# A change to a kernel

A Trainium2 kernel in Tile for eight cores. Each change is traced through the code before it is run; then its result is given, and at the end why.

## The inputs

From the reference program:

~~~python
kernel_name = 'mk_metaformer_d1_conv_nchw512_r4_e4b340'
~~~

The reference program's inputs, by name, type and shape, before any split over the cores:

~~~text
x: bfloat16 [16, 128, 32, 32]
L0_conv_Wq: bfloat16 [8, 128, 16]
L0_conv_Wk: bfloat16 [8, 128, 16]
L0_conv_Wv: bfloat16 [8, 128, 16]
L0_conv_Wproj: bfloat16 [128, 128]
L0_conv_bproj: bfloat16 [128]
L0_ffn_w_gating: bfloat16 [128, 16]
L0_ffn_w1: bfloat16 [16, 128, 512]
L0_ffn_w2: bfloat16 [16, 512, 128]
~~~

## The kernel

This version passes the check below. Parts that the changes do not touch are left out, as marked.

~~~python
import numpy as np
import concourse.bass as bass
from concourse import mybir
F32 = mybir.dt.float32
BF = mybir.dt.bfloat16
U32 = mybir.dt.uint32
ALU = mybir.AluOpType
ACTF = mybir.ActivationFunctionType
AX = mybir.AxisListType
def input_shard_spec():
    return {"x": (("core_a", "core_b", "hbm"), None, None, None)}
def _consts():
    import ml_dtypes
    k = np.arange(128)
    ident = np.eye(128)
    upper = (k[:, None] < k[None, :]).astype(np.float32)
    ones = np.ones((128, 128))
    sel = (k[:, None] == 32 * (k[None, :] // 32) + 16).astype(np.float32)
    cb = np.concatenate([ident, upper, ones, sel], axis=1).astype(ml_dtypes.bfloat16)
    ebase = np.tile(128.0 * np.arange(16)[None, :] + 8192.0, (128, 1))
    kb = (k % 32 == 16).astype(np.float32)[:, None]
    mhalf = np.full((128, 8), -0.5)
    cf = np.concatenate([ebase, kb, mhalf, k[:, None]], axis=1).astype(np.float32)
    return cb, cf
def kernel(tc, ins, outs):
    nc = tc.nc
    out = outs[0]
    x = ins["x"]
    cbn, cfn = _consts()
    cb_d = nc.inline_tensor(cbn, name="cbn")
    cf_d = nc.inline_tensor(cfn, name="cfn")
    from contextlib import ExitStack
    with ExitStack() as es:
        cp = es.enter_context(tc.sbuf_pool(name="const", bufs=1))
        bp = es.enter_context(tc.sbuf_pool(name="batch", bufs=2))
        pp = es.enter_context(tc.sbuf_pool(name="pexp", bufs=6))
        wp = es.enter_context(tc.sbuf_pool(name="work", bufs=2))
        dp = es.enter_context(tc.tile_pool(name="dram", bufs=1, space=bass.MemoryType.DRAM))
        psS = es.enter_context(tc.psum_pool(name="psS", bufs=3))
        psO = es.enter_context(tc.psum_pool(name="psO", bufs=1))
        psM = es.enter_context(tc.psum_pool(name="psM", bufs=1))
        X = [bp.tile([128, 1024], BF, name="X") for _ in range(2)]
        cb = cp.tile([128, 512], BF, name="cb")
        cf = cp.tile([128, 26], F32, name="cf")
        wst = cp.tile([128, 3, 8, 16], BF, name="wst")
        wqk = cp.tile([128, 2, 8, 32], BF, name="wqk")
        wpr = cp.tile([128, 2, 128], BF, name="wpr")
        wgb = cp.tile([128, 16], BF, name="wgb")
        w1 = cp.tile([128, 16, 512], BF, name="w1")
        w2 = cp.tile([128, 16, 4, 128], BF, name="w2")
        wgf = cp.tile([128, 16], F32, name="wgf")
        wgc = cp.tile([128, 16], F32, name="wgc")
        spin = cp.tile([128, 512], BF, name="spin")
# ... lines 54 to 56 left out
        for hh in range(2):
            nc.sync.dma_start(out=X[0][:, hh * 512:(hh + 1) * 512], in_=x[0].rearrange("c h w -> c (h w)")[:, hh * 512:(hh + 1) * 512])
        nc.scalar.dma_start(out=cb[:], in_=cb_d[:])
        for i, n in enumerate(("L0_conv_Wq", "L0_conv_Wk", "L0_conv_Wv")):
            (nc.scalar, nc.sync, nc.sync)[i].dma_start(out=wst[:, i], in_=ins[n].rearrange("h c d -> c h d"))
        nc.scalar.dma_start(out=cf[:], in_=cf_d[:])
        nc.sync.dma_start(out=X[1][:], in_=x[1].rearrange("c h w -> c (h w)"))
        nc.sync.dma_start(out=wgb[:], in_=ins["L0_ffn_w_gating"][:, :])
        for hg in range(2):
            for h in range(4):
                r = (hg * 4 + h) * 16
                nc.sync.dma_start(out=wpr[32 * h:32 * h + 16, hg, :], in_=ins["L0_conv_Wproj"][r:r + 16, :])
        nc.sync.dma_start(out=wpr[16:17, 0, :], in_=ins["L0_conv_bproj"][None, :])
        ident, upper, ones, sel = (cb[:, i * 128:(i + 1) * 128] for i in range(4))
        ebase, kb, mhalf, pidx = cf[:, 0:16], cf[:, 16:17], cf[:, 17:25], cf[:, 25:26]
        nc.gpsimd.tensor_copy(wqk[:, :, :, 0:16], wst[:, 0:2])
        nc.gpsimd.tensor_copy(wgf[:], wgb[:])
        nc.scalar.preload_act_table_set("natural_log_exp_and_others")
        def late_loads(after):
            for hh in range(2):
                d = nc.sync.dma_start(out=w1[:, hh * 8:hh * 8 + 8], in_=ins["L0_ffn_w1"][hh * 8:hh * 8 + 8].rearrange("e d h -> d e h"))
                tc.add_manual_dep(d.ins, after.ins.name, mybir.DependencyInfo(mybir.DependencyClass.Sync, mybir.DependencyReason.DATA), reason="late")
            for hh in range(2):
                d = nc.sync.dma_start(out=w2[:, hh * 8:hh * 8 + 8], in_=ins["L0_ffn_w2"][hh * 8:hh * 8 + 8].rearrange("e (p t) d -> p e t d", t=4))
                tc.add_manual_dep(d.ins, after.ins.name, mybir.DependencyInfo(mybir.DependencyClass.Sync, mybir.DependencyReason.DATA), reason="late")
        vaug = []
        for b in range(2):
            va = bp.tile([128, 8, 8, 32], BF, name="vaug")
            (nc.vector if b == 0 else nc.gpsimd).memset(va[:, :, :, 16:32], 1.0)
            vaug.append(va)
        wide = [True]
        used = [False]
        unit = [0]
        WARM = 256
        def warm(t, n):
            while n > 0:
                nc.tensor.matmul(t[:, 0:min(n, 512)], lhsT=spin[:, 0:128], rhs=spin[:, 0:min(n, 512)], start=True, stop=True)
                n -= 512
        def mtile(shape, dt, spin=WARM):
            n = 1
            for v in shape[1:]:
                n *= v
            if wide[0]:
                t = psS.tile([128, 2048 if dt == BF else 1024], dt, name="s")
            else:
                t = psM.tile([128, 512], F32, name="m")
                used[0] = True
                unit[0] += 1
                warm(t, spin)
                if dt == BF:
                    t = t[:].bitcast(BF)
            ap = t[:, 0:n]
            if len(shape) == 3:
                ap = ap.rearrange("p (a b) -> p a b", a=shape[1])
            elif len(shape) == 4:
                ap = ap.rearrange("p (a b c) -> p a b c", a=shape[1], b=shape[2])
            return ap
        qT, kT, XT = [None, None], [None, None], [None, None]
        def rstd_of(mv, n, eps, name, use_act):
            ve = wp.tile([128, n], F32, name=name + "_ve")
            nc.vector.tensor_scalar(out=ve[:], in0=mv, scalar1=eps, scalar2=None, op0=ALU.add)
            rs = wp.tile([128, n], F32, name=name + "_rs")
            if use_act:
                nc.scalar.activation(out=rs[:], in_=ve[:], func=ACTF.Ln)
                nc.scalar.activation(out=rs[:], in_=rs[:], func=ACTF.Exp, scale=-0.5)
            else:
                nc.gpsimd.tensor_tensor(out=rs[:], in0=ve[:], in1=mhalf[:, 0:n], op=ALU.pow)
            return rs
        def prologue(b, fresh=True):
            if fresh:
                XT[b] = bp.tile([128, 8, 128], BF, name="XT")
                qT[b] = bp.tile([128, 2, 1024], BF, name="qT")
                kT[b] = bp.tile([128, 2, 1024], BF, name="kT")
            w = wide[0]
            nj = 8
            for j0 in range(0, 8, nj):
                tp = mtile([128, nj * 128], BF)
                for j in range(nj):
                    nc.tensor.transpose(tp[:, j * 128:(j + 1) * 128], X[b][:, (j0 + j) * 128:(j0 + j + 1) * 128], ident)
                nc.vector.tensor_copy(XT[b][:, j0:j0 + nj].rearrange("p j c -> p (j c)"), tp)
                yield 0.7, 0
            st = wp.tile([128, 8, 6], F32, name="st")
            mv = wp.tile([128, 8, 2], F32, name="mv")
# ... lines 140 to 145 left out
            xs = bp.tile([128, 8, 128], BF, name="xs")
# ... lines 147 to 151 left out
            for hg in range(2):
                for which in range(2):
                    for c in range(0, 1024, cw):
# ... lines 155 to 158 left out
                        if which == 0:
                            nc.vector.tensor_scalar(out=qT[b][:, hg, c:c + cw], in0=ps, scalar1=0.25, scalar2=None, op0=ALU.mult)
                        elif w:
                            nc.scalar.activation(out=kT[b][:, hg, c:c + cw], in_=ps, func=ACTF.Identity, bias=kb)
                        else:
                            nc.vector.tensor_scalar(out=kT[b][:, hg, c:c + cw], in0=ps, scalar1=kb, scalar2=None, op0=ALU.add)
                        yield 0.7, 0
            nv = 4
            for jj in range(0, 8, nv):
                ps = mtile([128, nv, 128], F32)
                for j in range(nv):
                    nc.tensor.matmul(ps[:, j], lhsT=xs[:, jj + j, :], rhs=wst[:, 2].rearrange("p h d -> p (h d)"), start=True, stop=True)
                nc.vector.tensor_copy(vaug[b][:, jj:jj + nv, :, 0:16], ps.rearrange("p j (h d) -> p j h d", h=8))
                yield 0.65, 0
        def qk(b, xsf, which, hg, c, act=False):
            ps = mtile([128, 512], F32)
            nc.tensor.matmul(ps, lhsT=wqk[:, which, hg * 4:hg * 4 + 4, :].rearrange("p h d -> p (h d)"), rhs=xsf[:, c:c + 512], start=True, stop=True)
            if which == 0:
                nc.vector.tensor_scalar(out=qT[b][:, hg, c:c + 512], in0=ps, scalar1=0.25, scalar2=None, op0=ALU.mult)
            elif act:
                nc.scalar.activation(out=kT[b][:, hg, c:c + 512], in_=ps, func=ACTF.Identity, bias=kb)
            else:
                nc.vector.tensor_scalar(out=kT[b][:, hg, c:c + 512], in0=ps, scalar1=kb, scalar2=None, op0=ALU.add)
        def vproj(b, xs, jj):
            ps = mtile([128, 4, 128], F32)
            for j in range(4):
                nc.tensor.matmul(ps[:, j], lhsT=xs[:, jj + j, :], rhs=wst[:, 2].rearrange("p h d -> p (h d)"), start=True, stop=True)
            nc.vector.tensor_copy(vaug[b][:, jj:jj + 4, :, 0:16], ps.rearrange("p j (h d) -> p j h d", h=8))
        def first_batch():
            XT[0] = bp.tile([128, 8, 128], BF, name="XT")
            qT[0] = bp.tile([128, 2, 1024], BF, name="qT")
            kT[0] = bp.tile([128, 2, 1024], BF, name="kT")
            xs = bp.tile([128, 8, 128], BF, name="xs")
            xsf = xs[:].rearrange("p j c -> p (j c)")
            st = wp.tile([128, 8, 6], F32, name="st")
            mv = wp.tile([128, 8, 2], F32, name="mv")
# ... lines 195 to 207 left out
            def stats(h):
                for j in range(4 * h, 4 * h + 4):
                    nc.vector.bn_stats(out=st[:, j, :], in_=XT[0][:, j, :])
                for j in range(4 * h, 4 * h + 4):
                    nc.vector.bn_aggr(out=mv[:, j, :], in_=st[:, j, :])
                return rstd_of(mv[:, 4 * h:4 * h + 4, 1], 4, 1e-6, "p%d" % h, h == 0)
            def scaled(h, rs):
                for j in range(4):
                    nc.vector.tensor_scalar(out=xs[:, 4 * h + j, :], in0=XT[0][:, 4 * h + j, :], scalar1=mv[:, 4 * h + j, 0:1], scalar2=rs[:, j:j + 1], op0=ALU.subtract, op1=ALU.mult)
# ... lines 217 to 222 left out
            def rest():
# ... lines 224 to 237 left out
                yield 0.3, 0
            return rest()
        On = {}
        rden = cp.tile([128, 8, 16], F32, name="rden")
        x1T, x1c, tn, lg, mv2, rs2 = {}, {}, {}, {}, {}, {}
        def norm_o(b, tcn, hg, osb):
            o = wp.tile([128, 512], BF, name="On%d" % hg)
# ... lines 245 to 250 left out
            rx = wp.tile([128, 16, 32], BF, name="rcx")
            (nc.vector if wide[0] else nc.gpsimd).tensor_copy(rx[:], rs_.unsqueeze(2).to_broadcast([128, 16, 32]))
            yield 0.2, 0 if wide[0] else 3
            den = mtile([128, 512], F32)
            for j in range(4):
# ... lines 256 to 258 left out
        def post(b, tcn, fresh=True):
            if tcn == 0 and fresh:
                x1T[b] = bp.tile([128, 8, 128], F32, name="x1T")
                x1c[b] = bp.tile([128, 1024], F32, name="x1c")
                tn[b] = bp.tile([128, 8, 128], BF, name="tn")
                lg[b] = bp.tile([128, 8, 16], F32, name="lg")
                mv2[b] = bp.tile([128, 8, 2], F32, name="mv2")
                rs2[b] = bp.tile([128, 8], F32, name="rs2")
            o = [On[b, tcn, 0], On[b, tcn, 1]]
            j0 = tcn * 4
            nj = 4
            for ja in range(0, 4, nj):
                pa = mtile([128, nj * 128], F32)
                for hg in range(2):
                    nc.tensor.matmul(pa, lhsT=wpr[:, hg, :], rhs=o[hg][:, ja * 128:(ja + nj) * 128], start=(hg == 0), stop=(hg == 1))
                nc.vector.tensor_tensor(out=x1T[b][:, j0 + ja:j0 + ja + nj, :].rearrange("p j c -> p (j c)"), in0=pa, in1=XT[b][:, j0 + ja:j0 + ja + nj, :].rearrange("p j c -> p (j c)"), op=ALU.add)
                yield 0.7, 0
            for ja in range(0, 4, nj):
                pb = mtile([128, nj, 128], F32)
                for j in range(nj):
                    for hg in range(2):
                        nc.tensor.matmul(pb[:, j, :], lhsT=o[hg][:, (ja + j) * 128:(ja + j + 1) * 128], rhs=wpr[:, hg, :], start=(hg == 0), stop=(hg == 1))
                nc.vector.tensor_tensor(out=x1c[b][:, (j0 + ja) * 128:(j0 + ja + nj) * 128], in0=pb.rearrange("p j c -> p (j c)"), in1=X[b][:, (j0 + ja) * 128:(j0 + ja + nj) * 128], op=ALU.add)
                yield 0.7, 0
            st = wp.tile([128, 4, 6], F32, name="st2")
            for j in range(4):
                nc.vector.bn_stats(out=st[:, j, :], in_=x1T[b][:, j0 + j, :])
                nc.vector.bn_aggr(out=mv2[b][:, j0 + j, :], in_=st[:, j, :])
                yield 0.35, 0
            rs = rstd_of(mv2[b][:, j0:j0 + 4, 1], 4, 1e-5, "q", wide[0])
            (nc.vector if wide[0] else nc.gpsimd).tensor_copy(rs2[b][:, j0:j0 + 4], rs[:])
            pl = mtile([128, 4, 16], F32, 512)
            for j in range(4):
                nc.tensor.matmul(pl[:, j, :], lhsT=x1c[b][:, (j0 + j) * 128:(j0 + j + 1) * 128], rhs=wgc[:], start=True, stop=True)
            nc.vector.tensor_copy(lg[b][:, j0:j0 + 4, :], pl)
            yield 0.7, 1
            for j in range(j0, j0 + 4):
                nc.vector.tensor_scalar(out=tn[b][:, j, :], in0=x1T[b][:, j, :], scalar1=mv2[b][:, j, 0:1], scalar2=rs[:, j - j0:j - j0 + 1], op0=ALU.subtract, op1=ALU.mult)
                yield 0.2, 0
        def bc(ap, shape):
            return ap.unsqueeze(len(shape) - 1).to_broadcast(shape)
        sync_data = mybir.DependencyInfo(mybir.DependencyClass.Sync, mybir.DependencyReason.DATA)
        ixs, xrs, fin, ntot = {}, {}, {}, {}
        pcs, cts, last_tg = {}, {}, [None]
        def gate(u):
            b, j0 = u // 2, (u % 2) * 4
            S3 = [128, 4, 16]
            S4 = [128, 4, 2, 16]
            v, g = nc.vector, nc.gpsimd
            e_ = v if u == 3 else g
            l2 = lg[b][:, j0:j0 + 4, :]
            rs = rs2[b][:, j0:j0 + 4]
            m1 = wp.tile([128, 4], F32, name="m1")
            v.tensor_reduce(out=m1[:], in_=l2, axis=AX.X, op=ALU.max)
            d = wp.tile(S3, F32, name="gd")
            v.tensor_tensor(out=d[:], in0=l2, in1=bc(m1[:], S3), op=ALU.subtract)
            mk = wp.tile(S4, BF, name="mk")
            v.tensor_scalar(out=mk[:, :, 0, :], in0=d[:], scalar1=0.0, scalar2=None, op0=ALU.is_ge)
            d2 = wp.tile(S3, F32, name="gd2")
            v.scalar_tensor_tensor(out=d2[:], in0=mk[:, :, 0, :], scalar=-1e30, in1=d[:], op0=ALU.mult, op1=ALU.add)
            yield 0.6, 0
            m2 = wp.tile([128, 4], F32, name="m2")
            v.tensor_reduce(out=m2[:], in_=d2[:], axis=AX.X, op=ALU.max)
            v.tensor_tensor(out=mk[:, :, 1, :], in0=d2[:], in1=bc(m2[:], S3), op=ALU.is_ge)
            dr = wp.tile(S3, F32, name="gdr")
            e_.tensor_tensor(out=dr[:], in0=d[:], in1=bc(rs, S3), op=ALU.mult)
            m2r = wp.tile([128, 4], F32, name="m2r")
            e_.tensor_tensor(out=m2r[:], in0=m2[:], in1=rs, op=ALU.mult)
            yield 0.3, 1
            ee = wp.tile(S3, F32, name="gee")
            nc.scalar.activation(out=ee[:], in_=dr[:], func=ACTF.Exp)
            e2 = wp.tile([128, 4], F32, name="e2")
# ... lines 331 to 333 left out
            nc.tensor.matmul(pos[:, 0:4, :], lhsT=upper, rhs=v8, start=True, stop=False, skip_group_check=True)
            for j in range(4):
                nc.tensor.matmul(pos[:, j + 1:5, :], lhsT=ones, rhs=v8[:, j, :].unsqueeze(1).to_broadcast([128, 4 - j, 32]), start=False, stop=(j == 3), skip_group_check=True)
            pv = wp.tile([128, 5, 2, 16], F32, name="pv")
            v.tensor_copy(pv[:].rearrange("p j k e -> p j (k e)"), pos)
            yield 0.3, 1
            nt = cp.tile([128, 16], F32, name="nt%d" % u)
            ntot[u] = nt
            e_.tensor_tensor(out=nt[:], in0=pv[:, 4, 0, :], in1=pv[:, 4, 1, :], op=ALU.add)
            q = wp.tile(S4, F32, name="ixa")
            v.tensor_tensor(out=q[:, :, 1, :], in0=pv[:, 0:4, 1, :], in1=pv[:, 4, 0, :].unsqueeze(1).to_broadcast(S3), op=ALU.add)
            v.tensor_copy(q[:, :, 0, :], pv[:, 0:4, 0, :])
            if u >= 2:
                sm = wp.tile(S4, F32, name="ixb")
                v.scalar_tensor_tensor(out=sm[:], in0=q[:], scalar=1.0, in1=mk[:], op0=ALU.add, op1=ALU.mult)
                pc = cp.tile([128, 16, 4], BF, name="pc%d" % u)
                v.scalar_tensor_tensor(out=pc[:].rearrange("p e j -> p j e"), in0=sm[:, :, 0, :], scalar=-1.0, in1=sm[:, :, 1, :], op0=ALU.add, op1=ALU.add)
                pcs[u] = pc
                add(onehot(u), True, None, ("h", u))
            qo = wp.tile(S4, F32, name="ixb")
            v.tensor_scalar(out=qo[:], in0=q[:], scalar1=127.5, scalar2=1e6, op0=ALU.is_ge, op1=ALU.mult)
            v.tensor_tensor(out=q[:], in0=q[:], in1=qo[:], op=ALU.add)
            v.tensor_tensor(out=q[:], in0=q[:], in1=ebase.unsqueeze(1).to_broadcast([128, 8, 16]).rearrange("p (j k) e -> p j k e", k=2), op=ALU.add)
            v.tensor_tensor(out=q[:], in0=q[:], in1=mk[:], op=ALU.mult)
            yield 0.8, 0
            ixf = wp.tile([128, 4, 2], F32, name="ixf")
            v.tensor_reduce(out=ixf[:], in_=q[:], axis=AX.X, op=ALU.add)
            ix = cp.tile([128, 4, 2], U32, name="ix%d" % u)
            ixs[u] = ix
            none = wp.tile([128, 4, 2], F32, name="ixn")
            v.tensor_scalar(out=none[:], in0=ixf[:], scalar1=0.0, scalar2=1e6, op0=ALU.is_equal, op1=ALU.mult)
            v.scalar_tensor_tensor(out=ixf[:], in0=ixf[:], scalar=-8192.0, in1=none[:], op0=ALU.add, op1=ALU.add)
            v.tensor_scalar(out=ix[:], in0=ixf[:], scalar1=2048.0, scalar2=None, op0=ALU.min)
            z = wp.tile([128, 4], F32, name="z")
            v.tensor_reduce(out=z[:], in_=ee[:], axis=AX.X, op=ALU.add)
            dn = wp.tile([128, 4], F32, name="dn")
            v.scalar_tensor_tensor(out=dn[:], in0=z[:], scalar=1e-9, in1=e2[:], op0=ALU.mult, op1=ALU.add)
            v.tensor_scalar(out=dn[:], in0=dn[:], scalar1=1.0, scalar2=None, op0=ALU.add)
            gg = wp.tile([128, 2, 4], F32, name="gg")
# ... lines 373 to 377 left out
            for j in range(4):
                for k in range(2):
                    tg = wp.tile([128, 128], BF, name="tg", bufs=8)
                    last_tg[0] = v.tensor_scalar(out=tg[:], in0=tn[b][:, j0 + j, :], scalar1=gg[:, k, j:j + 1], scalar2=None, op0=ALU.mult)
                    dd = g.indirect_dma_start(out=xi_d[:, :], out_offset=bass.IndirectOffsetOnAxis(ap=ix[:, j, k:k + 1], axis=0), in_=tg[:], in_offset=None, bounds_check=2047, oob_is_err=False)
                    for q in scs:
                        tc.declare_no_dep(dd.ins, q.ins, reason="scatters write distinct rows")
                    scs.append(dd)
                yield 0.2, 1
            if u == 3:
# ... lines 388 to 390 left out
            xr = wp.tile([128, 16, 128], BF, name="xr")
            xrs[u] = xr
            for hh in range(2):
                dd = nc.sync.dma_start(out=xr[:, hh * 8:hh * 8 + 8, :], in_=xi_d[hh * 1024:hh * 1024 + 1024, :].rearrange("(e p) d -> p e d", p=128))
                for q in scs:
                    tc.add_manual_dep(dd.ins, q.ins.name, sync_data, reason="scattered rows")
            yield 0, 4
        chain = [False]
        progress = [0]
        alt = [0]
        def on_act():
            alt[0] += 1
            return wide[0] and (alt[0] % 3 > 0 if chain[0] else alt[0] % 2 > 0)
        def evac_copy(o, i):
            if on_act():
                nc.scalar.activation(out=o, in_=i, func=ACTF.Copy)
            else:
                nc.vector.tensor_copy(o, i)
        def experts(u):
            v = nc.vector
            eo_d = eo_ds.get(u)
            xr = xrs[u]
            xg = wp.tile([128, 16, 128], BF, name="xg")
            for eq in range(4):
                ps = mtile([128, 512], BF)
                for q in range(4):
                    nc.tensor.transpose(ps[:, q * 128:(q + 1) * 128], xr[:, 4 * eq + q, :], ident)
                evac_copy(xg[:, 4 * eq:4 * eq + 4, :].rearrange("p i c -> p (i c)"), ps)
                yield 0.4, 0
            hTs = {}
            ne = 2 if wide[0] else 1
            def w1_part(eq):
                for e in range(4 * eq, 4 * eq + 4, ne):
                    if e % 2 == 0:
                        hT = wp.tile([128, 2, 4, 128], BF, name="hT", bufs=4)
                    ph = mtile([128, ne * 4, 128], F32)
                    for i in range(ne):
                        hTs[e + i] = hT[:, (e + i) % 2]
                        for h in range(4):
                            nc.tensor.matmul(ph[:, 4 * i + h, :], lhsT=w1[:, e + i].rearrange("p (c t) -> p t c", t=4)[:, h, :], rhs=xg[:, e + i, :], start=True, stop=True)
                    hf = hT[:, e % 2:e % 2 + ne].rearrange("p i h c -> p (i h) c")
                    if on_act():
                        nc.scalar.activation(out=hf, in_=ph, func=ACTF.Relu)
                    else:
                        v.tensor_scalar(out=hf, in0=ph, scalar1=0.0, scalar2=None, op0=ALU.max)
                    progress[0] += u == 3
                    yield 0.7, 0
            def w2_part(eq):
                po = mtile([128, 4, 128], F32)
                for i in range(4):
                    for h in range(4):
                        nc.tensor.matmul(po[:, i, :], lhsT=hTs[4 * eq + i][:, h, :], rhs=w2[:, 4 * eq + i, h, :], start=(h == 0), stop=(h == 3))
                    if i < 3 and not wide[0]:
                        yield 0.3, 0, True
                eo = wp.tile([128, 4, 128], BF, name="eo")
                if wide[0]:
                    nc.scalar.activation(out=eo[:], in_=po, func=ACTF.Copy)
                else:
                    nc.vector.tensor_copy(eo[:], po)
                if u >= 2:
                    for i in range(4):
                        pend.append((eq, i, eo))
                    progress[0] += u == 3
                    yield 0.7, 0
                    return
                (nc.scalar if wide[0] else nc.sync).dma_start(out=eo_d[eq * 512:(eq + 1) * 512, :].rearrange("(q p) d -> p q d", p=128), in_=eo[:])
                yield 0.7, 0
            pend = []
            accs = []
            def drain():
                if pend and not accs:
                    assert wide[0]
                    accs.append(psO.tile([128, 512], F32, name="o"))
                while pend:
                    acc = accs[0]
                    eq, i, eo = pend.pop(0)
                    nc.tensor.matmul(acc[:], lhsT=eo[:, i, :], rhs=cts[u][eq][:, i * 512:(i + 1) * 512], start=(eq == 0 and i == 0), stop=(eq == 3 and i == 3))
            for eq in range(5):
                if eq < 4:
                    if wide[0]:
                        ne = 2
                    yield from w1_part(eq)
                    drain()
                if eq > 0:
                    yield from w2_part(eq - 1)
            if u >= 2:
                drain()
                if u == 3:
                    finish_last(accs[0])
                else:
                    nc.vector.tensor_tensor(out=fin[2][:, 0:512], in0=accs[0][:], in1=x1c[1][:, 0:512], op=ALU.add)
        def onehot(u):
            if u == 3:
                cts[u] = [t[:].rearrange("p a b -> p (a b)") for t in (qT[0], kT[0], qT[1], kT[1])]
            else:
                cts[u] = [cp.tile([128, 2048], BF, name="ct%d" % q)[:] for q in range(4)]
            ps = mtile([128, 128], BF, 512)
            nc.tensor.transpose(ps[0:64, :], pcs[u][:].rearrange("p e j -> p (e j)"), ident)
            pT = cp.tile([64, 128], BF, name="pT%d" % u)
            nc.vector.tensor_copy(pT[:], ps[0:64, :])
            yield 0.4, 0
            nc.sync.dma_start(out=pc_ds[u][:, :], in_=pT[:])
            for q in range(4):
                nc.sync.dma_start(out=cts[u][q], in_=pc_ds[u][q * 16:(q + 1) * 16, :].rearrange("a b -> (a b)").unsqueeze(0).to_broadcast([128, 2048]))
            yield 0, 3
            for q in range(4):
                nc.vector.tensor_scalar(out=cts[u][q], in0=cts[u][q], scalar1=pidx, scalar2=None, op0=ALU.is_equal)
                yield 0.6, 0
        def finish_last(acc):
            parts = [fin[3][:, c * 256:(c + 1) * 256] for c in range(2)]
            every = [everys[1][:, :, c * 256:(c + 1) * 256] for c in range(2)]
            for c in range(2):
                nc.vector.tensor_tensor(out=parts[c], in0=acc[:, c * 256:(c + 1) * 256], in1=x1c[1][:, 512 + c * 256:768 + c * 256], op=ALU.add)
            with tc.collective(replica_groups=[list(range(8))], shared_outs=every, sems=2) as cc:
                for c in range(2):
                    cc.remote_dma_broadcast_einops(every[c], parts[c], remote_sem=cc.sems[c], repeat="R p f -> S p R f")
                for c in range(2):
                    cc.wait_inc(cc.sems[c], 16, acquire=[every[c]])
            for c in range(2):
                (nc.sync, nc.scalar)[c].dma_start(out=out.rearrange("(r b) c h w -> b c r (h w)", b=2)[1][:, :, 512 + c * 256:768 + c * 256], in_=every[c])
        def combine(u):
            b, j0 = u // 2, (u % 2) * 4
            ix = ixs[u]
            G = wp.tile([128, 4, 2, 128], BF, name="G")
            for j in range(4):
                for k in range(2):
                    nc.gpsimd.indirect_dma_start(out=G[:, j, k, :], out_offset=None, in_=eo_ds[u][:], in_offset=bass.IndirectOffsetOnAxis(ap=ix[:, j, k:k + 1], axis=0), bounds_check=2175, oob_is_err=False)
                yield 0, 1
            yield 0, (12 if u == 0 else 1)
            while u and progress[0] < 3:
                yield 0, 1
            pf = mtile([128, 4, 128], F32)
            for j in range(4):
                for k in range(2):
                    nc.tensor.matmul(pf[:, j, :], lhsT=G[:, j, k, :], rhs=ident, start=(k == 0), stop=(k == 1))
            nc.vector.tensor_tensor(out=fin[u][:, 0:512], in0=pf.rearrange("p j c -> p (j c)"), in1=x1c[b][:, j0 * 128:(j0 + 4) * 128], op=ALU.add)
        def exact_attention(b, tcn):
            v = nc.vector
            o = [wp.tile([128, 512], BF, name="On%d" % hg) for hg in range(2)]
            for j in range(4):
                tok = slice((tcn * 4 + j) * 128, (tcn * 4 + j + 1) * 128)
                U = psO.tile([128, 512], F32, name="o")
                for h in range(8):
                    hg, r = h // 4, slice(32 * (h % 4), 32 * (h % 4) + 32)
                    sc = mtile([128, 2, 512], F32)
                    for c in range(2):
                        nc.tensor.matmul(sc[:, c, :], lhsT=qT[b][r, hg, tok], rhs=kT[b][r, hg, c * 512:(c + 1) * 512], start=True, stop=True)
                    m = wp.tile([128, 1], F32, name="xm")
                    v.tensor_reduce(out=m[:], in_=sc, axis=AX.XY, op=ALU.max)
                    v.tensor_scalar(out=m[:], in0=m[:], scalar1=-1.0, scalar2=None, op0=ALU.mult)
                    p = pp.tile([128, 2, 512], BF, name="P")
# ... lines 542 to 545 left out
                    pt = pp.tile([128, 2, 512], BF, name="P")
                    v.tensor_copy(pt[:].rearrange("p a b -> p (a b)"), tp)
                    for s in range(8):
                        nc.tensor.matmul(U[:, h * 32:(h + 1) * 32], lhsT=pt[:, s // 4, (s % 4) * 128:(s % 4 + 1) * 128], rhs=vaug[b][:, s, h, :], start=(s == 0), stop=(s == 7))
                u3 = U[:, 0:256].rearrange("p (h d) -> p h d", h=8)
                rd = wp.tile([128, 8], F32, name="xr8")
                v.reciprocal(rd[:], u3[:, :, 16])
                ot = wp.tile([128, 16, 32], BF, name="rcx")
# ... lines 554 to 560 left out
        def exact_moe(b):
# ... lines 562 to 566 left out
            m1 = fp.tile([128, 8], F32, name="fm1", bufs=1)
            v.tensor_reduce(out=m1[:], in_=l2[:], axis=AX.X, op=ALU.max)
            d = fp.tile(S3, F32, name="fd", bufs=1)
            v.tensor_tensor(out=d[:], in0=l2[:], in1=bc(m1[:], S3), op=ALU.subtract)
            mk = fp.tile(S4, BF, name="fmk", bufs=1)
            v.tensor_scalar(out=mk[:, :, 0, :], in0=d[:], scalar1=0.0, scalar2=None, op0=ALU.is_ge)
            d2 = fp.tile(S3, F32, name="fd2", bufs=1)
            rank = fp.tile([128, 16], F32, name="frk", bufs=1)
            v.tensor_scalar(out=rank[:], in0=ebase, scalar1=-1.0 / 128, scalar2=81.0, op0=ALU.mult, op1=ALU.add)
            def first(k):
                w = fp.tile(S3, F32, name="fw", bufs=1)
                t = fp.tile([128, 8], F32, name="fwm", bufs=1)
                v.tensor_tensor(out=w[:], in0=mk[:, :, k, :], in1=rank[:].unsqueeze(1).to_broadcast(S3), op=ALU.mult)
                v.tensor_reduce(out=t[:], in_=w[:], axis=AX.X, op=ALU.max)
                v.tensor_tensor(out=mk[:, :, k, :], in0=w[:], in1=bc(t[:], S3), op=ALU.is_equal)
            first(0)
            v.scalar_tensor_tensor(out=d2[:], in0=mk[:, :, 0, :], scalar=-1e30, in1=d[:], op0=ALU.mult, op1=ALU.add)
            m2 = fp.tile([128, 8], F32, name="fm2", bufs=1)
# ... lines 585 to 601 left out
            pv = fp.tile([128, 9, 2, 16], F32, name="fpv", bufs=1)
# ... lines 603 to 617 left out
            for e in range(16):
                for c in range(2):
                    hT = zbig[:].rearrange("p (a q) c -> p a (q c)", a=4)
                    for h in range(0, 4, 2):
                        ph = mtile([128, 2, 512], F32)
# ... lines 623 to 634 left out
            for j in range(8):
                nc.tensor.transpose(tp[:, j * 128:(j + 1) * 128], ab[:, j, :], ident)
            v.tensor_tensor(out=x1c[b][:], in0=tp, in1=x1c[b][:], op=ALU.add)
        LIMIT = 128.5
        bad = cp.tile([128, 4], F32, name="bad")
        def suspect(col, us, ds):
            v = nc.vector
            t = wp.tile([128, 4], F32, name="sus")
            for i, u in enumerate(us):
                dd = v.tensor_reduce(out=t[:, 0:1], in_=ntot[u][:], axis=AX.X, op=ALU.max)
                if u == 3:
                    tc.add_manual_dep(dd.ins, last_tg[0].ins.name, sync_data, reason="behind the scatters' rows")
# ... lines 647 to 659 left out
        def width(u):
            return 516 if u == 1 else 512
        everys = {}
        for u in range(4):
            fin[u] = cp.tile([128, width(u)], BF, name="fin%d" % u)
        def send(u):
# ... lines 666 to 668 left out
            elif u not in everys:
                everys[u] = cp.tile([128, 8, width(u)], BF, name="every%d" % u)
            every = everys[u][:, :, 0:width(u)]
            with tc.collective(replica_groups=[list(range(8))], shared_outs=[every], sems=1) as cc:
                (recv,) = cc.sems
                cc.remote_dma_broadcast_einops(every, fin[u][:], remote_sem=recv, repeat="R p f -> S p R f")
                cc.wait_inc(recv, 16, acquire=[every])
            def store():
                nc.sync.dma_start(out=out.rearrange("(r b) c h w -> b c r (h w)", b=2)[b][:, :, c:c + 512], in_=every[:, :, 0:512])
            return store
        def deliver(u):
            store = send(u)
            yield 0, 8
            while u == 0 and progress[0] < 1:
                yield 0, 1
            store()
            if u == 1:
                m = wp.tile([128, 1], F32, name="mxr")
                nc.vector.tensor_reduce(out=m[:], in_=everys[1][:, :, 512], axis=AX.X, op=ALU.max)
                nc.vector.tensor_scalar(out=fl[:], in0=m[:], scalar1=0.5, scalar2=None, op0=ALU.is_ge)
            yield 0, 0
        rest0 = first_batch()
        zbig = pp.tile([128, 16, 128], BF, name="zbig", bufs=1)
        nc.gpsimd.memset(zbig[:], 0.0)
        xi_ds, eo_ds = {}, {}
        pc_ds = {u: dp.tile([64, 128], BF, name="pc%d" % u) for u in (2, 3)}
        for u in range(2):
            eo_ds[u] = dp.tile([2176, 128], BF, name="eo%d" % u)
            nc.sync.dma_start(out=eo_ds[u][2048:2176, :], in_=zbig[:, 0, :])
        for u in range(4):
            xi_ds[u] = dp.tile([2048, 128], BF, name="xi%d" % u)
            nc.sync.dma_start(out=xi_ds[u][:, :].rearrange("(q p) d -> p q d", p=128), in_=zbig[:])
        onesf = cp.tile([128, 128], F32, name="onesf")
        nc.gpsimd.memset(onesf[:], 1.0 / 128)
        blocks = [(b, t, hg, s, h) for b in range(2) for t in range(2) for hg in range(2) for s in range(8) for h in range(4)]
        groups = [blocks[i:i + 2] for i in range(0, len(blocks), 2)]
        P = {}
        O = {}
        def emit_S(g):
            ps = psS.tile([128, 2, 512], F32, name="s")
            for i, (b, t, hg, s, h) in enumerate(groups[g]):
                nc.tensor.matmul(ps[:, i, :], lhsT=kT[b][32 * h:32 * h + 32, hg, s * 128:(s + 1) * 128], rhs=qT[b][32 * h:32 * h + 32, hg, t * 512:(t + 1) * 512], start=True, stop=True)
            n = len(groups[g])
            p = pp.tile([128, 2, 512], BF, name="P")
            a = nc.scalar.activation(out=p[:, 0:n, :], in_=ps[:, 0:n, :], func=ACTF.Exp)
            if g == 4:
                late_loads(a)
            P[g] = p
        def emit_AV(g):
            p = P.pop(g)
            for i, (b, t, hg, s, h) in enumerate(groups[g]):
                if s == 0 and h == 0:
                    O[b, t, hg] = psO.tile([128, 512], F32, name="o")
                o = O[b, t, hg]
                nc.tensor.matmul(o[32 * h:32 * h + 32, :], lhsT=vaug[b][:, s, hg * 4 + h, :], rhs=p[:, i, :], start=(s == 0), stop=(s == 7))
                if s == 7 and h == 3:
                    osb = wp.tile([128, 512], BF, name="osb")
                    nc.vector.tensor_copy(osb[:], O.pop((b, t, hg))[:])
                    add(norm_o(b, t, hg, osb), True, None, 2 * b + t)
                    if hg == 1:
                        add(post(b, t), True, lambda u=2 * b + t: [(gate(u), True, lambda: [(experts(u), False, lambda: after_experts(u))], u)], 2 * b + t)
        guarded = [False]
        unsent = []
        def after_experts(u):
            if u == 3:
                return []
            if u == 2:
                return after_combine(u)
            return [(combine(u), True, lambda: after_combine(u), ("c", u))]
        def after_combine(u):
            if guarded[0]:
                return [(deliver(u), True, None, ("c", u))]
            unsent.append(u)
            return []
        fl = cp.tile([128, 1], U32, name="fl")
        def flags():
            yield 0, 5
            v = nc.vector
            suspect(2, [3], slice(6, 8))
            bb = wp.tile([128, 4], BF, name="badb")
# ... lines 749 to 751 left out
            for c in range(512, 516):
                v.tensor_reduce(out=fin[1][:, c:c + 1], in_=pt, axis=AX.X, op=ALU.max)
            yield 0, 0
            guarded[0] = True
            for u in unsent:
                add(deliver(u), True, None, ("c", u))
        def redo():
            v = nc.vector
            for b in range(2):
                v.memset(vaug[b][:], 1.0)
                for _ in prologue(b, False):
                    pass
# ... lines 764 to 768 left out
                for c in range(2):
                    u = 2 * b + c
                    v.tensor_copy(fin[u][:, 0:512], x1c[b][:, c * 512:(c + 1) * 512])
                    send(u)()
        gens = []
        now = [0]
        debt = [0.0]
        def add(gen, front_, then=None, key=None):
            (gens.insert(nfront(), [gen, now[0] + 1, True, then, key]) if front_ else gens.append([gen, now[0], False, then, key]))
        def nfront():
            return sum(1 for q in gens if q[2])
        def pump(budget):
            now[0] += 1
            debt[0] = max(debt[0] - budget, -budget)
            while debt[0] < 0:
                for q in ([hold[0]] if hold[0] else list(gens)):
                    blocked = q[2] and any(r[2] and r[4] == q[4] for r in gens[:gens.index(q)])
                    if q[1] <= now[0] and not blocked:
                        used[0] = False
                        try:
# ... lines 789 to 797 left out
                        q[1] = now[0] + dl
                        if (used[0] and c > 0.3) or hold[0]:
                            return
                        break
                else:
                    return
        def tail_step():
            now[0] += 1
            for front_ in (True, False):
                for q in list(gens):
                    if q[2] != front_ or (hold[0] and hold[0] is not q and not front_):
                        continue
                    if q[2] and any(r[2] and r[4] == q[4] for r in gens[:gens.index(q)]):
                        continue
                    if q[1] > now[0]:
# ... lines 813 to 821 left out
                    if hold[0] is q:
                        hold[0] = None
                    if not front_:
                        break
        hold = [None]
        add(rest0, True, None, "p0")
        add(prologue(1), False)
        ng = len(groups)
        wide[0] = False
        with tc.manual_schedule(engines={mybir.EngineType.PE}):
            emit_S(0)
            emit_S(1)
            emit_S(2)
            for g in range(0, ng, 2):
# ... lines 836 to 840 left out
                pump(1.7)
                if not unit[0] and not hold[0]:
                    mtile([128, 512], F32, 512)
                if g > 0:
# ... lines 845 to 851 left out
            emit_AV(ng - 1)
        wide[0] = True
        chain[0] = True
        suspect(0, [0, 1, 2], slice(0, 6))
        with tc.manual_schedule(engines={mybir.EngineType.PE}):
            while gens:
                tail_step()
        with tc.If(nc.values_load(fl[0:1, 0:1], min_val=0, max_val=1)):
            redo()
~~~

## The check

Each version is built for the chip and then run in the instruction-level simulator with its race detector on. The run must end, and the outputs must be finite and agree with the reference within bounds. A version can fail by a data race, a semaphore race, a deadlock, NaN or inf, wrong values, a read of memory that it has not written, or a refusal by the build. The simulator fills memory that was never written with NaN and refuses most reads of bytes that still belong to an earlier tile. Tile gives a tile its slot at its first write; tiles of one tag take their slots in the order in which the code first writes them, while other ready work may be reordered; a deadlock over slots is found when the kernel is built.

## Change 1, to the kernel above

~~~diff
--- before.py
+++ after.py
@@ -343,7 +343,7 @@
             q = wp.tile(S4, F32, name="ixa")
             v.tensor_tensor(out=q[:, :, 1, :], in0=pv[:, 0:4, 1, :], in1=pv[:, 4, 0, :].unsqueeze(1).to_broadcast(S3), op=ALU.add)
             v.tensor_copy(q[:, :, 0, :], pv[:, 0:4, 0, :])
-            if u >= 2:
+            if u >= 1:
                 sm = wp.tile(S4, F32, name="ixb")
                 v.scalar_tensor_tensor(out=sm[:], in0=q[:], scalar=1.0, in1=mk[:], op0=ALU.add, op1=ALU.mult)
                 pc = cp.tile([128, 16, 4], BF, name="pc%d" % u)
@@ -409,6 +409,7 @@
         def experts(u):
             v = nc.vector
             eo_d = eo_ds.get(u)
+            b, j0 = u // 2, (u % 2) * 4
             xr = xrs[u]
             xg = wp.tile([128, 16, 128], BF, name="xg")
             for eq in range(4):
@@ -442,12 +443,12 @@
                         nc.tensor.matmul(po[:, i, :], lhsT=hTs[4 * eq + i][:, h, :], rhs=w2[:, 4 * eq + i, h, :], start=(h == 0), stop=(h == 3))
                     if i < 3 and not wide[0]:
                         yield 0.3, 0, True
-                eo = wp.tile([128, 4, 128], BF, name="eo")
+                eo = wp.tile([128, 4, 128], BF, name="eo", bufs=8)
                 if wide[0]:
                     nc.scalar.activation(out=eo[:], in_=po, func=ACTF.Copy)
                 else:
                     nc.vector.tensor_copy(eo[:], po)
-                if u >= 2:
+                if u >= 1:
                     for i in range(4):
                         pend.append((eq, i, eo))
                     progress[0] += u == 3
@@ -458,9 +459,10 @@
             pend = []
             accs = []
             def drain():
+                if not wide[0]:
+                    return
                 if pend and not accs:
-                    assert wide[0]
-                    accs.append(psO.tile([128, 512], F32, name="o"))
+                    accs.append(psO.tile([128, 512], F32, name="o") if u == 2 else psM.tile([128, 512], F32, name="m"))
                 while pend:
                     acc = accs[0]
                     eq, i, eo = pend.pop(0)
@@ -473,28 +475,36 @@
                     drain()
                 if eq > 0:
                     yield from w2_part(eq - 1)
-            if u >= 2:
+            if u >= 1:
+                while not wide[0]:
+                    yield 0, 1
                 drain()
                 if u == 3:
                     finish_last(accs[0])
                 else:
-                    nc.vector.tensor_tensor(out=fin[2][:, 0:512], in0=accs[0][:], in1=x1c[1][:, 0:512], op=ALU.add)
+                    nc.vector.tensor_tensor(out=fin[u][:, 0:512], in0=accs[0][:], in1=x1c[b][:, j0 * 128:(j0 + 4) * 128], op=ALU.add)
         def onehot(u):
             if u == 3:
                 cts[u] = [t[:].rearrange("p a b -> p (a b)") for t in (qT[0], kT[0], qT[1], kT[1])]
             else:
-                cts[u] = [cp.tile([128, 2048], BF, name="ct%d" % q)[:] for q in range(4)]
+                cts[u] = [cp.tile([128, 2048], BF, name="ct%d_%d" % (u, q))[:] for q in range(4)]
             ps = mtile([128, 128], BF, 512)
             nc.tensor.transpose(ps[0:64, :], pcs[u][:].rearrange("p e j -> p (e j)"), ident)
             pT = cp.tile([64, 128], BF, name="pT%d" % u)
             nc.vector.tensor_copy(pT[:], ps[0:64, :])
+            nc.sync.dma_start(out=pc_ds[u][:, :], in_=pT[:])
             yield 0.4, 0
-            nc.sync.dma_start(out=pc_ds[u][:, :], in_=pT[:])
+            while u not in xrs:
+                yield 0, 1
             for q in range(4):
                 nc.sync.dma_start(out=cts[u][q], in_=pc_ds[u][q * 16:(q + 1) * 16, :].rearrange("a b -> (a b)").unsqueeze(0).to_broadcast([128, 2048]))
             yield 0, 3
+            while u == 2 and 3 not in xrs:
+                yield 0, 1
             for q in range(4):
-                nc.vector.tensor_scalar(out=cts[u][q], in0=cts[u][q], scalar1=pidx, scalar2=None, op0=ALU.is_equal)
+                dd = nc.vector.tensor_scalar(out=cts[u][q], in0=cts[u][q], scalar1=pidx, scalar2=None, op0=ALU.is_equal)
+                if u == 2:
+                    tc.add_manual_dep(dd.ins, last_tg[0].ins.name, sync_data, reason="behind the scatters' rows")
                 yield 0.6, 0
         def finish_last(acc):
             parts = [fin[3][:, c * 256:(c + 1) * 256] for c in range(2)]
@@ -517,8 +527,6 @@
                     nc.gpsimd.indirect_dma_start(out=G[:, j, k, :], out_offset=None, in_=eo_ds[u][:], in_offset=bass.IndirectOffsetOnAxis(ap=ix[:, j, k:k + 1], axis=0), bounds_check=2175, oob_is_err=False)
                 yield 0, 1
             yield 0, (12 if u == 0 else 1)
-            while u and progress[0] < 3:
-                yield 0, 1
             pf = mtile([128, 4, 128], F32)
             for j in range(4):
                 for k in range(2):
@@ -691,8 +699,8 @@
         zbig = pp.tile([128, 16, 128], BF, name="zbig", bufs=1)
         nc.gpsimd.memset(zbig[:], 0.0)
         xi_ds, eo_ds = {}, {}
-        pc_ds = {u: dp.tile([64, 128], BF, name="pc%d" % u) for u in (2, 3)}
-        for u in range(2):
+        pc_ds = {u: dp.tile([64, 128], BF, name="pc%d" % u) for u in (1, 2, 3)}
+        for u in range(1):
             eo_ds[u] = dp.tile([2176, 128], BF, name="eo%d" % u)
             nc.sync.dma_start(out=eo_ds[u][2048:2176, :], in_=zbig[:, 0, :])
         for u in range(4):
@@ -732,7 +740,7 @@
         def after_experts(u):
             if u == 3:
                 return []
-            if u == 2:
+            if u > 0:
                 return after_combine(u)
             return [(combine(u), True, lambda: after_combine(u), ("c", u))]
         def after_combine(u):
~~~

### Trace

1. Hunks in order.
 - `gate`: `if u >= 1` brings `sm`, a const tile `pc1`, `pcs[1]` and `add(onehot(1), ...)` to unit 1.
 - `experts`: adds `b, j0`. Tag `eo` goes from the pool's 2 slots to `bufs=8`. `u >= 1` now queues on `pend` instead of storing to `eo_d`.
 - `drain`: returns while narrow. The accumulator is psO `o` for unit 2, otherwise psM `m`.
 - End of `experts`: units 1 to 3 idle until wide; the sum goes to `fin[u]` from `x1c[b]`.
 - `onehot`: const tiles named `"ct%d_%d" % (u, q)`, an earlier store of `pT`, waits on `xrs`, and a manual dependency for u == 2.
 - `combine`: the `progress` wait is removed.
 - DRAM: `pc_ds` gains key 1, `eo_ds` loses key 1.
 - `after_experts`: unit 1 skips `combine`.

2. `gate` for u = 1. `pc1` is [128, 16, 4] BF16, 128 bytes per partition, written by `scalar_tensor_tensor` before `onehot(1)` reads `pcs[1]`. `pc_ds[1]` exists under its new key. The name is bound before it is read. `sm` shares tag `ixb` with `qo`, two slots, written in code order. Nothing fails here.

3. `eo_ds` for unit 1. Does anything still read `eo_ds[1]`? `experts` uses `eo_ds.get(u)`, which gives None. The store through `eo_d[...]` is reached only after the `u >= 1` branch has returned, so only for u = 0. `combine(1)` is never created, because `if u > 0: return after_combine(u)`. The removed `progress` wait tested `while u and ...`, and `combine` now runs for u = 0 only, so the wait would have been skipped anyway.

4. `fin` indices. Unit 1: b = 0, j0 = 4, so `x1c[0][:, 512:1024]`. Unit 2: b = 1, j0 = 0, so `x1c[1][:, 0:512]`, as before. Unit 1 writes `fin[1][:, 0:512]`; columns 512 to 515 come from `flags`. The indices are right.

5. `eo` slots. A unit produces four `eo` tiles, held in `pend` until drained. Unit 1 may hold 4 while narrow and unit 2 may add 4, which makes 8. Unit 3's first tile reuses unit 1's slot, freed by unit 1's drain on TensorE. Does the narrow early return starve the ring? Unit 1 waits with four tiles and eight slots exist, so it does not.

6. PSUM. psS has 3 tiles of 1024 FP32, two banks each: 6 banks. psO and psM have one each: total 8. The change adds no tag. Unit 1's accumulator takes tag `m`; once wide, `mtile` uses psS only. Unit 3's accumulator follows on `m` after unit 1's read by VectorE. The accumulation starts once, at `eq == 0 and i == 0`, and the 512 columns fill one bank. No second group shares that bank.

7. `onehot` order. For u = 2 the compares now wait for `3 in xrs`, that is until `gate(3)` has set `xrs[3]`. `drain` in `experts(2)` reads `cts[2][eq]`, and nothing printed in `drain` waits for those compares. Could the read be traced first? In the tail, fronts run before the one background step, and `experts(2)` spends four transposes, then W1 parts, then a W2 part before its first drain with `pend` non-empty, about eleven steps. `gate(3)` needs more than ten yields after `post`. How far each has come when the tail begins depends on lines left out of `pump`. This stays possible, not shown.

8. SBUF space. The old code aliases unit 3's one-hot matrices to `qT` and `kT`, while unit 2 had four const tiles of 4096 bytes. The new names carry `u`, so `ct1_0`..`ct1_3` and `ct2_0`..`ct2_3` are eight distinct tags in a pool with `bufs=1`: 32768 bytes, where 16384 stood. `eo` grows from 2048 to 8192. `pc1` adds 128 and `pT1` 256. The growth is 16384 + 6144 + 384 = 22912 bytes per partition, so the total needs adding up.

9. Const pool, new version, bytes per partition.
 - `cb` 1024, `cf` 104, `wst` 768, `wqk` 1024, `wpr` 512, `wgb` 32, `wgf` and `wgc` 128, `spin` 1024, `rden` 512: 5128.
 - `w1` and `w2`: 32768, giving 37896.
 - `nt` 256, `pc` 384, `ix` 128, `pT` 768, `bad` and `fl` 20, `onesf` 512: 2068, giving 39964.
 - `fin` 3 × 1024 + 1032 = 4104, giving 44068.
 - ct tiles 32768, giving 76836.
 - `every1` is 8 × 516 × 2 = 8256, giving 85092. `every0`, if it has its own tile, adds 8192, giving 93284. The choice lies partly in the lines left out of `send`.

10. Batch pool, two slots each: X 4096, vaug 8192, XT 4096, qT 8192, kT 8192, xs 4096, x1T 8192, x1c 8192, tn 4096, lg 1024, mv2 128, rs2 64. Sum 58560.
 Pexp: P 6 × 2048 = 12288, plus zbig 4096: 16384.
 Work: xr 8192, xg 8192, hT 8192, eo 8192, tg 2048, G 4096, On0 and On1 4096, osb 2048, rcx 2048 give 47104. Gate tiles gd, mk, gd2, gdr, gee at 512 each, pv 1280, ixa and ixb 1024 each give 5888. st, mv, st2 give 704; part of the printed tiny tiles about 448. Sum about 54144.

11. Total with a single `every` tile: 85092 + 58560 + 16384 + 54144 = 214180. With two: 222372. The Trainium skill's SBUF page gives 224 KiB active per partition and about 208 KiB usable after the 16 KiB descriptor scratch. The smaller sum is over by about 1,300 bytes, the larger by about 9,500. Tiles in lines left out and the `fp` tiles of `exact_moe` (at least 3360 printed) can only add. The old version with two `every` tiles comes to 199460, which leaves about 13 KiB before those: it fits, and 22912 more does not.

12. Can the allocations overlap in time? The const tiles have one slot per tag and the pools stay open for the whole `ExitStack`, so `ct1_*` do not give their bytes to `ct2_*`; a shared name would do that, and the new names remove it. The space finding stands.

13. Weighing. Indices, PSUM banks, `eo` slots and DRAM keys hold. Step 7's ordering of `cts[2]` is possible but rests on unseen lines. The space overrun is independent of the schedule and would be met at allocation in the build. The forecast is a refusal for lack of SBUF; the uncertainty is the exact limit the builder uses and the hidden branch of `send`.

Verdict before the run: the build refuses it (chance of passing: 12 in 100).

### Result

The version was refused by the build.

~~~text
ValueError: Not enough space for pool "work" with 57.09375 kb per partition, max_allocated=0 in MemoryType.SB. There was 35.46875 kb per partition left
Pool allocated at kernel.py:45
~~~

## Trying a fix

Steps 8 and 11 found it: pool "work" wants 57.09375 kb with 35.46875 kb left, 22144 bytes short. The ct tags (16384) and `eo` with `bufs=8` (6144) cause it; unit 1 can use batch 0's dead tiles. Step 7's unordered `cts[2]` needs a guard too.

~~~diff
--- before.py
+++ after.py
@@ -300,5 +300,5 @@
         sync_data = mybir.DependencyInfo(mybir.DependencyClass.Sync, mybir.DependencyReason.DATA)
         ixs, xrs, fin, ntot = {}, {}, {}, {}
-        pcs, cts, last_tg = {}, {}, [None]
+        pcs, cts, last_tg, hot = {}, {}, [None], set()
         def gate(u):
             b, j0 = u // 2, (u % 2) * 4
@@ -444,9 +444,12 @@
                     if i < 3 and not wide[0]:
                         yield 0.3, 0, True
-                eo = wp.tile([128, 4, 128], BF, name="eo", bufs=8)
+                if u == 1:
+                    eo = (tn[0], XT[0])[eq // 2][:, (eq % 2) * 4:(eq % 2) * 4 + 4, :]
+                else:
+                    eo = wp.tile([128, 4, 128], BF, name="eo", bufs=4)[:]
                 if wide[0]:
-                    nc.scalar.activation(out=eo[:], in_=po, func=ACTF.Copy)
+                    nc.scalar.activation(out=eo, in_=po, func=ACTF.Copy)
                 else:
-                    nc.vector.tensor_copy(eo[:], po)
+                    nc.vector.tensor_copy(eo, po)
                 if u >= 1:
                     for i in range(4):
@@ -455,10 +458,10 @@
                     yield 0.7, 0
                     return
-                (nc.scalar if wide[0] else nc.sync).dma_start(out=eo_d[eq * 512:(eq + 1) * 512, :].rearrange("(q p) d -> p q d", p=128), in_=eo[:])
+                (nc.scalar if wide[0] else nc.sync).dma_start(out=eo_d[eq * 512:(eq + 1) * 512, :].rearrange("(q p) d -> p q d", p=128), in_=eo)
                 yield 0.7, 0
             pend = []
             accs = []
             def drain():
-                if not wide[0]:
+                if not wide[0] or u not in hot:
                     return
                 if pend and not accs:
@@ -477,7 +480,9 @@
                     yield from w2_part(eq - 1)
             if u >= 1:
-                while not wide[0]:
+                while not wide[0] or u not in hot:
                     yield 0, 1
                 drain()
+                if u == 1:
+                    cts.pop(u)
                 if u == 3:
                     finish_last(accs[0])
@@ -487,4 +492,7 @@
             if u == 3:
                 cts[u] = [t[:].rearrange("p a b -> p (a b)") for t in (qT[0], kT[0], qT[1], kT[1])]
+            elif u == 1:
+                cts[u] = [t[:].rearrange("p a b -> p (a b)") for t in (qT[0], kT[0], zbig)]
+                cts[u].append(vaug[0][:].rearrange("p a b c -> p (a b c)"))
             else:
                 cts[u] = [cp.tile([128, 2048], BF, name="ct%d_%d" % (u, q))[:] for q in range(4)]
@@ -495,5 +503,5 @@
             nc.sync.dma_start(out=pc_ds[u][:, :], in_=pT[:])
             yield 0.4, 0
-            while u not in xrs:
+            while u not in xrs or (u == 3 and 1 in cts):
                 yield 0, 1
             for q in range(4):
@@ -507,4 +515,5 @@
                     tc.add_manual_dep(dd.ins, last_tg[0].ins.name, sync_data, reason="behind the scatters' rows")
                 yield 0.6, 0
+            hot.add(u)
         def finish_last(acc):
             parts = [fin[3][:, c * 256:(c + 1) * 256] for c in range(2)]
@@ -522,5 +531,5 @@
             b, j0 = u // 2, (u % 2) * 4
             ix = ixs[u]
-            G = wp.tile([128, 4, 2, 128], BF, name="G")
+            G = wp.tile([128, 4, 2, 128], BF, name="G", bufs=1)
             for j in range(4):
                 for k in range(2):
~~~

Unit 1's matrices leave the const pool (16384 bytes), its outputs leave `eo`, which keeps four slots (4096), and the single `G` saves 2048: 22528 against 22144 missing. `hot` keeps every `drain` behind its traced compares, and popping `cts[1]` keeps unit 3 off matrices still needed. The margin is only 384 bytes. Left-out lines could still read a reused tile, likely `zbig`, and later drains could upset the PE order. Passing is more likely than not. Chance of passing: 66 in 100.

The patched version passed the check.

The run confirms that the patched version fits and passes; it was not run on a chip. The patch cures the shortage and keeps unit 1 on the one-hot path. It gives up four of the change's eight `eo` slots and the second `G` slot. The cause's "needs a guard too" is unproven: no run tested `hot` or `cts.pop(u)` alone, and both can move drains later. Reusing `zbig` was a guess at left-out lines.

## Why change 1 failed

The deciding rule comes from the message: a pool must fit in what the earlier pools leave. Const tags have one slot each and the pools stay open in the `ExitStack`, so unit 2's matrices could not take unit 1's bytes. Before the change the pools "const" and "work" were smaller: step 8's growth of 22912 bytes less the 22144 missing leaves 768 bytes that were free at this point. `pc1` and `pT1` take 384 of those, so the patch could recover less than step 8's full growth and still fit.

On a chip. The build refuses this version, so no program exists and nothing reaches a chip.

The trace in hindsight. The forecast was right. Step 8's count of the growth and step 12's point that `ct1_*` and `ct2_*` hold separate bytes decided it. Step 11's "leaves about 13 KiB before those" was a count that left tiles out, the printed `fp` tiles of `exact_moe` among them; by the message and step 8's growth, 768 bytes were left. Its totals and its limit rested on unseen lines and on a figure the message does not print.

Step 7's "more than ten yields" is not on the page: the printed lines of `gate` give nine when run (one of them yields four times in its loop), eight of them before `xrs[u] = xr`; left-out lines may add some. Its doubt about `cts[2]` is not settled by the refusal. The patched version traces those compares before the drain by construction, so its pass does not show whether the order was wrong without the guard.

To carry over. When a change renames a one-slot tile per unit or raises `bufs`, multiply out the added bytes and compare them with the space that all the pools open at the same time leave free. Here that growth exceeded the spare bytes whatever the schedule.
